# A change to a kernel

A Trainium2 kernel in raw Bass. Each change is traced through the code before it is run; then its result is given, and at the end why.

## The inputs

From the reference program:

~~~python
kernel_name = 'mk_gnn_resnorm_d1_gnn_r8_7ff9af'
~~~

The reference program's inputs, by name, type and shape:

~~~text
x: float32 [1250, 768]
src: int32 [40000]
dst: int32 [40000]
edge_type_3: int32 [40000]
L0_gnn_W1: float32 [3, 768, 768]
L0_gnn_q1: float32 [768, 4]
L0_gnn_k1: float32 [768, 4]
L0_gnn_b1: float32 [768]
L0_gnn_W2: float32 [3, 768, 768]
L0_gnn_q2: float32 [768, 1]
L0_gnn_k2: float32 [768, 1]
L0_gnn_b2: float32 [768]
~~~

## The kernel

This version passes the check below. Parts that the changes do not touch are left out, as marked.

~~~python
import itertools
from contextlib import ExitStack
import concourse.bass as bass
from concourse import mybir
P = 128
F32 = mybir.dt.float32
F32R = mybir.dt.float32r
BF16 = mybir.dt.bfloat16
I32 = mybir.dt.int32
U32 = mybir.dt.uint32
U16 = mybir.dt.uint16
ALU = mybir.AluOpType
# ... lines 13 to 15 left out
Z_EPS = 1e-16
# ... lines 17 to 22 left out
def rgat(nc, x, src, dst, etype, W1, q1, k1, b1, W2, q2, k2, b2, out):
    N, F = x.shape
# ... lines 25 to 28 left out
    KT = F // P
    NT = (N + P - 1) // P
    NP = NT * P
    U1 = 2 * R * NT
    TAIL = N - (NT - 1) * P
    RS = R * NT
# ... lines 35 to 37 left out
    HC = F // 2 + QC2
    HF = F // 2
    EP = 80
    EC = E // EP
    NW = NP // WIN
    SW = NW // 2
    WM = RS * WIN
    RUNL = RUN * P
    PADL = RUNL
# ... lines 47 to 58 stand in the diff
    assert EP * EC == E and R == 3 and H == 4 and WM * 2 <= 512 and NW <= 2 * P and HD * 2 == HF
    UNITS = [(b, t) for t0 in (0, DT) for b in range(2) for t in range(t0, t0 + DT)] + [(b, t) for b in range(2, 2 * R) for t in range(NT)]
    NU = len(UNITS)
    FIRSTU = [min(u for u, (b, t) in enumerate(UNITS) if b == b_) for b_ in range(2 * R)]
    LASTU = [max(u for u, (b, t) in enumerate(UNITS) if b == b_) for b_ in range(2 * R)]
    QKB = 3
# ... lines 65 to 71 stand in the diff
        def sb(name, shape, dt=F32):
            return ctx.enter_context(nc.sbuf_tensor(name, shape, dt))
        def sem(name):
# ... lines 75 to 83 stand in the diff
        b1b, b2b = bb[:, 0:F], bb[:, F:2 * F]
        zm = sb("zm", [P, 512], BF16)
        NMISC = max(2 * F, WM // 2 + P // 2 + KT * 2 * H + NT * (QC + R * H) + NT * R * H + 4 * NT * H + NT * QC)
        misc_at = nc.sbuf_base
        misc = sb("misc", [P, NMISC])
# ... lines 89 to 95 stand in the diff
            assert at[0] <= NMISC
            return misc[:, at[0] - n:at[0]]
        i_m = early(WM // 2).bitcast(BF16)
        i_s = early(P // 2).bitcast(BF16)
        qv1 = early(KT * 2 * H).rearrange("p (k h) -> p k h", k=KT)
# ... lines 101 to 105 left out
        qk2t = sb("qk2t", [P, NT, QC2])
# ... lines 107 to 112 left out
        ps = [ctx.enter_context(nc.psum_tensor(f"ps{i}", [P, 512], F32)) for i in range(8)]
        def cut(at, n):
            assert at + n <= ARENA, (at, n)
            return ar[:, at:at + n]
        WS = KT * F
        wslot = [cut(i * WS, WS).rearrange("p (k f) -> p k f", k=KT) for i in range(2)]
        pos = [2 * WS]
        def take(n):
            pos[0] += n
            return cut(pos[0] - n, n)
# ... lines 123 to 147 left out
        pos[0] = 2 * WS
# ... lines 149 to 154 left out
        pos[0] = 0
        NX = 5
# ... lines 157 to 159 left out
        e1_at = pos[0]
        e1 = [take(2 * DH).rearrange("p (h d) -> p h d", h=2) for _ in range(5)]
        e1 = [e1[-1]] + e1[:-1]
        assert e1_at + 4 * 2 * DH >= 2 * WS and e1_at <= WS
        hst = take(DT * HF).rearrange("p (t f) -> p t f", t=DT)
        hmn = take(DT * HF).rearrange("p (t f) -> p t f", t=DT)
        abr_at = pos[0]
        abr = take(R * 4 * DH).rearrange("p (r c d) -> p r c d", r=R, c=4)
        def take_r(name, n):
            pos[0] += -pos[0] % 8
            take(n)
# ... lines 171 to 177 stand in the diff
        NRAW, KR = 4, 2
        def fp32r(name, at, n):
            assert at + n <= ARENA
            return nc.alloc_sbuf_tensor_at(name, [P, n], F32R, offset=arena_at + at * 4)
        w2_raw = [cut(at, n).rearrange("p (k f) -> p k f", k=KT) for at, n in ((AT_A0, WS2[0]), (AT_A1, WS2[1]))]
        w2_lo = [fp32r(f"w2_lo{i}", at, n)[:, :].rearrange("p (k f) -> p k f", k=KT) for i, (at, n) in enumerate(((AT_A0, WS2[0]), (AT_A1, WS2[1])))]
        w2_hi = [fp32r(f"w2_hi{i}", at, n)[:, :].rearrange("p (k f) -> p k f", k=KT) for i, (at, n) in enumerate(((AT_B0, WS2[0]), (AT_B1, WS2[1])))]
        xt_hi = fp32r("xt_hi", AT_HI, NT * F)[:, :].rearrange("p (t k s) -> p t k s", t=NT, k=KT)
        xt_lo = nc.alloc_sbuf_tensor_at("xt_lo", [P, NT * F], F32R, offset=xT_at)[:, :].rearrange("p (t k s) -> p t k s", t=NT, k=KT)
        stg2 = [fp32r("stg2_0", AT_STG, F), nc.alloc_sbuf_tensor_at("stg2_1", [P, F], F32R, offset=b1b_at),
                nc.alloc_sbuf_tensor_at("stg2_2", [P, F], F32R, offset=misc_at)]
        stg2 = [s[:, :].rearrange("p (a f) -> p a f", a=2) for s in stg2]
        NSTG = len(stg2)
        raw2 = [cut(AT_RAW + i * KR * HF, KR * HF).rearrange("p (k f) -> p k f", k=KR) for i in range(NRAW)]
        qrow = [cut(AT_ROW, F), cut(AT_RAW + NRAW * KR * HF, F)]
        assert AT_RAW + NRAW * KR * HF + F <= AT_W
        Mk2 = cut(AT_RAW, R * NP).rearrange("p (h d) -> p h d", h=R)
        cneg2 = [misc[:, F:F + NP // 2].bitcast(BF16), cut(AT_ROW, NP // 2).bitcast(BF16), b2b[:, 0:NP // 2].bitcast(BF16)]
        NM2 = len(cneg2)
        w2p = misc[:, F + NP // 2:F + NP // 2 + 3 * KT * QC2].rearrange("p (b k c) -> p b k c", b=3, k=KT)
        assert AT_RAW + R * NP <= AT_W
        NG = 3
# ... lines 200 to 248 stand in the diff
        xr_in = [sem(f"xr_in{i}") for i in range(NX)]
        ab_in = [sem(f"ab_in{i}") for i in range(R)]
        xres_in = [sem(f"xres_in{i}") for i in range(NXR)]
        w2_in = [sem(f"w2_in{i}") for i in range(2)]
        raw_in = [sem(f"raw_in{i}") for i in range(NRAW)]
        x2_out = [sem(f"x2_out{i}") for i in range(NSTG)]
        x2_in = [sem(f"x2_in{i}") for i in range(NX2)]
# ... lines 256 to 269 left out
        CPH = KT // KR
        NDOT = 2 * R * CPH
        DOT_AT = {7 + (7 * c) // 6: c for c in range(NDOT)}
        COL_AT = max(DOT_AT) + 1
        QK_AT = FIRSTU[QKB]
# ... lines 275 to 282 stand in the diff
        RING = NX
        PAIRS = NW // 2
        PRE = 4
        WT_AT = {(i - PRE) * 7 // 3: i for i in range(PRE, R * KT)}
        WQ_AT = {p + 2: i for p, i in WT_AT.items()}
# ... lines 288 to 304 left out
        def bank1(g, i):
            return ps[(DT * g + i) % 8]
        def ht_banks(g):
            return bank1(g + 1, DT), bank1(g + 1, DT + 1)
        NB1 = 4
        def unit1_bank(u):
            return ps[2 + u % NB1]
        def wt_bank(i):
# ... lines 313 to 326 stand in the diff
            return w_in[n % 2], 16 * (n // 2 + 1)
        def used(n):
            if n < R:
                return S["wq_done"], (n + 1) * KT
            return S["t_done"], (n - R + 1) * 2 * NT
        block = ctx.enter_context(nc.Block())
        @block.sync
        def _(sp):
            for t, a in ((dsti, dst), (srci, src), (eti, etype)):
                sp.dma_start(t[0:EP, :], a.rearrange("(p c) -> p c", p=EP)).then_inc(S["edges_in"], 16)
            sp.dma_start(qv1[:, :, 0:H], q1.rearrange("(k p) h -> p k h", p=P), allow_slow_non_contiguous=True).then_inc(S["qv_in"], 16)
            sp.dma_start(qv1[:, :, H:2 * H], k1.rearrange("(k p) h -> p k h", p=P), allow_slow_non_contiguous=True).then_inc(S["qv_in"], 16)
            sp.wait_ge(S["code_ready"], 1)
            sp.dma_start(code_d[0:E].rearrange("(p c) -> p c", p=EP), code[0:EP, :]).then_inc(S["code_out"], 16)
            sp.dma_start(code_d[E:E + PADL].rearrange("(a c) -> a c", a=1), f1[0:1, 0:PADL]).then_inc(S["code_out"], 16)
            sp.wait_ge(S["x_zero"], 1)
            sp.dma_start(x_sb[:, 0:XG, :], x[0:XG * P, :].rearrange("(t p) f -> p t f", p=P)).then_inc(S["x_in"], 16)
# ... lines 344 to 349 left out
            def load_w2(b):
                if b >= 2:
                    sp.wait_ge(S["t_done"], U1 + LASTU[b - 2] + 1)
                w = W2[b // 2].rearrange("(k p) f -> p k f", p=P)[:, :, (b % 2) * HF:(b % 2 + 1) * HF]
                sp.dma_start(w2_raw[b % 2][:, :, 0:HF], w).then_inc(w2_in[b % 2], 16)
            def load_raw(c):
                r, b, k0 = c // (2 * CPH), c // CPH % 2, c % CPH * KR
                if c >= NRAW:
                    sp.wait_ge(S["dot"], 2 * KR * (c - NRAW + 1))
# ... lines 359 to 362 left out
            sp.dma_start(w_b0[:, :, 0:HF], W1[0].rearrange("(k p) f -> p k f", p=P)[:, :, 0:HF]).then_inc(S["b0_in"], 16)
# ... lines 364 to 373 left out
            for u, (b, t) in enumerate(UNITS1):
                if u == AB1_AT:
# ... lines 376 to 380 left out
                    sp.wait_ge(S["t_done"], 4 * NT)
                    for i in range(NX):
                        sp.dma_start(xring[i], xr_d[i, 0]).then_inc(xr_in[i], 16)
                sp.wait_ge(S["t_evac"], u + 1)
                sp.dma_start(xr_d[b // 2 * NT + t, b % 2], stg1[u % NS1]).then_inc(xr_out[u % NS1], 16)
                if u == 2 * NT - 1:
                    load_w(5)
# ... lines 388 to 393 stand in the diff
                    with sp.Fori(0 if g or r else 1, NT // NX) as j:
                        for i in range(NX):
                            sp.wait_ge(S["a_used"], j * NX + ((g * R + r) * NT + i + 1))
                            sp.dma_start(xring[i], xr_d[bass.ds(j * NX + (r * NT + i), 1), hp].squeeze(0)).then_inc(xr_in[i], 16)
                    sp.wait_ge(S["e_ready"], (g * R + r + 1) * NT)
                    if g + 1 < NG1:
                        load_ab1(g + 1, r)
                    elif r == 0:
                        load_w2(0)
                    elif r == R - 1:
                        load_w2(1)
            def load_ab2(g, r):
                d0, d1 = PARTS[g]
                sp.dma_start(ab2r[:, r, :, 0:d1 - d0], ab2_d[r * 2:r * 2 + 2, d0:d1].partition_broadcast(P)).then_inc(ab_in[r], 16)
# ... lines 408 to 414 stand in the diff
                else:
                    q = next(q for q in range(s - 1, -1, -1) if x2_slot(q)[0] == i)
                    sp.wait_ge(S["a_used"], RING + NST + q + 1)
# ... lines 418 to 423 stand in the diff
            for u, (b, t) in enumerate(UNITS):
                if u == AB2_AT:
                    ab_store(L2)
                    for r in range(R):
                        load_ab2(0, r)
                sp.wait_ge(S["t_evac"], U1 + u + 1)
                n = b // 2 * NT + t
                sp.dma_start(xr2_d[n][:, :, b % 2 * HF:(b % 2 + 1) * HF], stg2[u % NSTG].bitcast(F32)).then_inc(x2_out[u % NSTG], 16)
                if u == 6:
                    sp.wait_ge(S["h_tr"], 3 * NG1)
                    sp.dma_start(qrow[1], k2.rearrange("f h -> h f").broadcast_to([P, F])).then_inc(S["row_in"], 16)
                    for c in range(NRAW):
                        load_raw(c)
                for b_ in range(2, 2 * R):
                    if u == LASTU[b_ - 2]:
# ... lines 439 to 477 stand in the diff
            pool.wait_ge(S["pool_ready"], 1)
            io = dict(allow_small_or_imprecise_dtypes=True)
            nc.gpsimd.affine_select(out=ident[:, :], in_=ident[:, :], compare_op=ALU.not_equal, fill=1.0,
                                    base=0, pattern=[[-1, P]], channel_multiplier=1).then_inc(S["consts"], 1)
            nc.gpsimd.iota(wrow, [[1, NW]], base=0, channel_multiplier=0, **io).then_inc(S["consts"], 1)
            nc.gpsimd.iota(small[:, 0:2], [[SW, 2]], base=0, channel_multiplier=1, **io).then_inc(S["consts"], 1)
            nc.gpsimd.memset(onesf[:, :], 1.0).then_inc(S["consts"], 1)
            nc.gpsimd.iota(wid, [[SW, 2], [0, RUN], [1, SW]], base=0, channel_multiplier=0, **io).then_inc(S["consts"], 1)
            nc.gpsimd.iota(i_m[:, :], [[1, WM]], base=0, channel_multiplier=0, **io).then_inc(S["consts"], 1)
            nc.gpsimd.iota(i_s[:, :], [[1, P]], base=0, channel_multiplier=0, **io).then_inc(S["consts"], 1)
            nc.gpsimd.memset(zm[:, :], 0.0).then_inc(S["consts"], 1)
            pool.wait_ge(S["code_out"], 32)
            pool.wait_ge(S["row_ready"], 1)
            for s in range(2):
                nc.gpsimd.indirect_dma_start(rowb[0:SW, s, :], None, code_d[0:E].rearrange("(p c) -> p c", c=EC),
                                             bass.IndirectOffsetOnAxis(smalli[0:SW, s:s + 1], 0)).then_inc(S["rows_in"], 16)
# ... lines 494 to 501 left out
        def _(act):
            copy = ACT.Copy
            n = 0
            for t0 in range(0, NT, XG):
                for kt in range(KT):
                    w = min(XG, NT - t0) * P
                    act.wait_ge(S["x_tr"], n + 1)
                    nc.scalar.activation(xT[:, kt, t0 * P:t0 * P + w], ps[n % 2][:, 0:w], copy).then_inc(S["xt_ready"], 1)
                    n += 1
            def wq_out(i):
# ... lines 512 to 514 left out
                nc.scalar.activation(o, ps[6 + i % 2][:, 0:2 * H].rearrange("p (a h) -> p a h", a=2), copy).then_inc(S["wq_ready"], 1)
# ... lines 516 to 522 left out
            def transform_out(u):
# ... lines 524 to 526 left out
                act.wait_ge(S["t_done"], u + 1)
# ... lines 528 to 531 left out
                if b == 0:
                    nc.scalar.activation(qk1t[:, t, :], v[:, HF:HF + QC], copy)
                    nc.scalar.activation(ks1[:, t, :], v[:, HF + QC // 2:HF + QC], copy, scale=SLOPE).then_inc(S["qk_ready"], 1)
                nc.scalar.activation(o, v[:, 0:HF].rearrange("p (h c) -> p h c", h=2), copy).then_inc(S["t_evac"], 1)
            def mask1(i):
                if i == 0:
                    act.wait_ge(S["ct_final"], 1)
                    act.wait_ge(S["t_done"], NT)
                if i >= NCN:
                    act.wait_ge(S["mk_step"], (i - NCN + 1) * H)
                nc.scalar.activation(cneg[i % NCN], Ct[:, i, :], copy, bias=-BIG, scale=2 * BIG).then_inc(S["mk_cneg"], 1)
# ... lines 543 to 546 left out
            act.sem_inc(S["c_ready"], 2)
# ... lines 548 to 573 left out
            def ht_out(g, c):
# ... lines 575 to 578 left out
                nc.scalar.activation(xTt[:, dh * DT + 4, hp * 3 + c, :], b[:, 0:P], copy, bias=-1.0).then_inc(S["ht_ready"], 1)
# ... lines 580 to 582 left out
            for g in range(NG1):
                hp, dh = group1(g)
                for r in range(R):
                    act.wait_ge(ab_in[r], 16 * (g + 1))
                    for t in range(NT):
                        if g == 0 and r == 0 and t == 1:
                            act.wait_ge(S["t_done"], U1)
                        step = g * RS + r * NT + t
                        act.wait_ge(S["a_used"], step + 1)
# ... lines 592 to 601 left out
            def w2_upper(b, i):
                act.wait_ge(w2_in[b % 2], 16 * (b // 2 + 1))
                if b >= 2:
                    act.wait_ge(S["t_done"], U1 + LASTU[b - 2] + 1)
                if b == 1:
                    act.wait_ge(S["a_used"], RING + NST)
                nc.scalar.activation(w2_hi[b % 2][:, 3 * i:3 * i + 3, 0:HF], w2_raw[b % 2][:, 3 * i:3 * i + 3, 0:HF], copy).then_inc(S["w2_hi_ready"], 1)
            def xt_upper(t):
                lo, hi = t * F, (t + 1) * F - 1
                last_x = 5 if hi >= e2_at else hi // XB + 1
                if lo < e2_at:
                    act.wait_ge(S["a_used"], RING + NST - 5 + last_x)
                if hi >= e2_at and lo < e1_at:
                    act.wait_ge(S["e2_free"], NST + 2)
                if hi >= e1_at:
                    act.wait_ge(S["a_used"], RING + NST - 5 + min(5, (hi - e1_at) // (2 * DH) + 2))
                if t >= DT:
                    act.wait_ge(S["ht_ready"], 3 * NG1)
                nc.scalar.activation(xt_hi[:, t], xTt[:, t], copy).then_inc(S["xt_hi_ready"], 1)
            def unit_out(u):
                b, t = UNITS[u]
                act.wait_ge(S["t_done"], U1 + u + 1)
                if b == QKB:
                    nc.scalar.activation(qk2t[:, t, :], unit_bank(u)[:, HF:HC], copy).then_inc(S["qk2_ready"], 1)
# ... lines 626 to 629 left out
                nc.scalar.activation(stg2[u % NSTG][:, 0, :], unit_bank(u)[:, 0:HF], copy).then_inc(S["x2_hi_ready"], 1)
# ... lines 631 to 633 left out
            def mask2(i):
                t, r = i // R, i % R
                if i >= NM2:
                    act.wait_ge(S["mk2_step"], i - NM2 + 1)
                nc.scalar.activation(cneg2[i % NM2], Ct[:, r * NT + t, :], copy, bias=-BIG, scale=2 * BIG).then_inc(S["mk2_mask"], 1)
# ... lines 639 to 651 left out
            for u in range(2, NU):
# ... lines 653 to 659 left out
                if u == COL_AT:
                    act.wait_ge(S["col_sum"], 1)
                    nc.scalar.activation(w2_hi[1][:, :, HF:HC], w2p[:, 2], copy).then_inc(S["col_hi"], 1)
                if u == LASTU[QKB]:
                    act.wait_ge(S["qk2_ready"], NT)
                    nc.scalar.activation(ks2[:, :, :], qk2t[:, :, R:QC2], copy, scale=SLOPE)
                if u + 1 in MAX2:
                    for i in range(masks, MAX2[u + 1]):
                        mask2(i)
# ... lines 669 to 688 stand in the diff
                act.wait_ge(S["am_ready"], n + 1)
                if n >= NG:
                    act.wait_ge(S["a_used"], RING + NST + n - NG + 1)
                nc.scalar.activation(g_hi[n % NG][:, 0:d1 - d0], g1[n % NG][:, 0:d1 - d0], copy).then_inc(S["ah_ready"], 1)
            for g, (d0, d1) in enumerate(PARTS):
                w = d1 - d0
                for j in range(RS):
# ... lines 696 to 699 left out
                    if n >= NG:
                        act.wait_ge(S["a_ready"], NST + n - NG + 1)
                    nc.scalar.activation(g1[n % NG][:, 0:w], ab2r[:, r, 0, 0:w], ACT.Exp, bias=qk2t[:, t, R + r:R + r + 1])
                    nc.scalar.activation(g2[n % 2][:, 0:w], ab2r[:, r, 1, 0:w], ACT.Exp, bias=ks2[:, t, r:r + 1]).then_inc(S["e_ready"], 1)
# ... lines 704 to 722 stand in the diff
            pe.wait_ge(S["consts"], 8)
            pe.wait_ge(S["ranks"], 1)
            for s in range(2):
                last = mm(ps[7][0:SW, s:s + 1], G[0:EP, s * SW:(s + 1) * SW], onesf[0:EP, 0:1], start=True, stop=True)
            last.then_inc(S["ranks"], 1)
            n = 0
            for t0 in range(0, NT, XG):
                if t0 == 0:
                    pe.wait_ge(S["x_in"], 16)
# ... lines 732 to 747 left out
            def wt_transposes(i):
# ... lines 749 to 753 left out
                if i == 1:
                    pe.wait_ge(S["edi_ready"], 1)
# ... lines 756 to 759 left out
            def wq_product(i):
# ... lines 761 to 763 left out
                else:
                    pe.wait_ge(S["row_ready"], 1)
                    pe.wait_ge(S["qv_in"], 32)
# ... lines 767 to 770 left out
            def unit1_step(u, kt):
                b, t = UNITS1[u]
                if kt == 0:
                    if u == 0:
                        pe.wait_ge(S["b0_in"], 16)
# ... lines 776 to 784 left out
                if kt == KT - 1:
                    last.then_inc(S["t_done"], 1)
            def unit(u):
                b, t = UNITS[u]
                w = HC if b == QKB else HF
                if u == FIRSTU[b]:
                    pe.wait_ge(S["w2_ready"], 2 * (b + 1))
                    if b == QKB:
                        pe.wait_ge(S["col_lo"], 1)
# ... lines 794 to 799 left out
                if u >= NB2:
                    pe.wait_ge(S["t_evac"], U1 + u - NB2 + 1)
# ... lines 802 to 804 left out
                last.then_inc(S["t_done"], 1)
# ... lines 806 to 811 left out
            mm(ps[1][0:1, 0:1], small[:, 8:9], onesf[:, 0:1], start=True, stop=True).then_inc(S["flag_tot"], 1)
            pe.sem_inc(S["c_done"], 2)
# ... lines 814 to 852 left out
            def mk2_transpose(t):
                if t == 0:
                    pe.wait_ge(S["mk2_step"], RS)
                if t >= 2:
                    pe.wait_ge(S["mk2_red"], t - 1)
                for r in range(R):
                    last = nc.tensor.transpose(ps[(7, 0)[t % 2]][:, r * P:(r + 1) * P], Mk2[:, r, t * P:(t + 1) * P], ident[:, :])
                last.then_inc(S["mk2_tr"], 1)
# ... lines 861 to 881 left out
            pe.sem_inc(S["a_used"], RING)
            pe.wait_ge(S["ab_rows"], 1)
            pe.wait_ge(S["t_evac"], U1 - 1)
            for g in range(NG1):
                if g == 1:
                    pe.wait_ge(S["t_evac"], U1)
                if g >= 2:
                    pe.wait_ge(S["ht_ready"], 3 * (g - 1))
                def step(r, t, tiles):
# ... lines 891 to 903 left out
                    if tiles[-1] == DT - 1:
                        last.then_inc(S["a_used"], 1)
                step(0, 0, range(3))
                step(0, 0, range(3, DT))
                for r in range(R):
                    for t in range(NT):
                        if r == R - 1 and t in HT_AT and g:
                            h_transposes(g - 1, HT_AT.index(t))
                        if r or t:
                            step(r, t, range(DT))
            for u in range(NU):
# ... lines 915 to 917 left out
                    if 0 <= t < NT:
                        mk2_transpose(t)
                if u == AB2_AT:
                    ab_transposes(L2)
# ... lines 922 to 959 stand in the diff
            links = [0]
            def link(ins):
                links[0] += 1
                ins.then_inc(S["chain"], 1)
                dve.wait_ge(S["chain"], links[0])
            V.memset(x_sb[:, NT - 1, :], 0.0).then_inc(S["x_zero"], 1)
            V.memset(f1[0:1, 0:PADL], float(2047 * CODE_DST)).then_inc(S["chain"], 1)
            links[0] += 1
            dve.wait_ge(S["edges_in"], 48)
            link(V.scalar_tensor_tensor(tmpf[0:EP, :], eti[0:EP, :], float(CODE_TYPE), srci[0:EP, :], ALU.mult, ALU.add))
            link(V.scalar_tensor_tensor(code[0:EP, :], dsti[0:EP, :], float(CODE_DST), tmpf[0:EP, :], ALU.mult, ALU.add))
            dve.sem_inc(S["code_ready"], 1)
            dve.wait_ge(S["consts"], 8)
            link(V.tensor_scalar(wrow, wrow, float(WIN * CODE_DST), None, ALU.mult))
            link(V.tensor_scalar(small[:, 2:4], small[:, 0:2], float(WIN * CODE_DST), None, ALU.mult))
            V.tensor_scalar(G[0:EP, :], wrow[0:EP, :], code[0:EP, 0:1], None, ALU.is_gt).then_inc(S["ranks"], 1)
            dve.wait_ge(S["ranks"], 2)
            link(V.tensor_scalar(small[0:SW, 4:6], ps[7][0:SW, 0:2], -1.0, 0.0, ALU.add, ALU.max))
            V.tensor_copy(smalli[0:SW, 0:2], small[0:SW, 4:6]).then_inc(S["row_ready"], 1)
            dve.wait_ge(S["rows_in"], 32)
# ... lines 980 to 997 left out
            dve.sem_inc(S["edi_ready"], 1)
# ... lines 999 to 1008 left out
            V.tensor_copy(smalli[0:1, 4:5], ps[1][0:1, 0:1]).then_inc(S["flag_ready"], 1)
# ... lines 1010 to 1022 left out
            with dve.If(held < E):
# ... lines 1024 to 1027 left out
                dve.sem_inc(S["fb_used"], 1)
                with dve.Fori(0, NW) as w:
                    dve.sem_inc(S["fb_free"], 1)
                    V.tensor_scalar(wid_[0:EP, 0:EC], f0_[0:EP, 0:EC], float(WIN * CODE_DST), wrow[0:EP, bass.ds(w, 1)], ALU.mult, ALU.is_equal).then_inc(S["fb_c"], 1)
                    dve.wait_ge(S["fb_c"], w * 2 + 1)
                    V.scalar_tensor_tensor(mcode_[0:EP, 0:EC], f1_[0:EP, 0:EC], 1.0, wid_[0:EP, 0:EC], ALU.add, ALU.mult).then_inc(S["fb_c"], 1)
# ... lines 1034 to 1041 left out
                    V.tensor_copy(Ct[:, :, bass.ds(w * WIN, WIN)], ps[0][:, 0:WM].rearrange("p (a b) -> p a b", b=WIN)).then_inc(S["fb_evac"], 1)
                    dve.wait_ge(S["fb_evac"], w + 1)
                fb_links = links[0] - before
            with dve.Else():
                dve.sem_inc(S["chain"], fb_links)
# ... lines 1047 to 1064 left out
            def reduce1(u, t):
                i = u * NT + t
                dve.wait_ge(S["mk_tr"], i + 1)
                V.reduce_max(mk1[:, t, u, :], ps[MKB[i % 4]][:, 0:H * P].rearrange("p (c s) -> p c s", c=H), AX).then_inc(S["mk_red"], 1)
            def reduce2(t):
                dve.wait_ge(S["mk2_tr"], t + 1)
                V.reduce_max(mk2[:, t, :, 0], ps[(7, 0)[t % 2]][:, 0:R * P].rearrange("p (c s) -> p c s", c=R), AX).then_inc(S["mk2_red"], 1)
# ... lines 1072 to 1093 left out
            dve.sem_inc(S["ct_final"], 1)
# ... lines 1095 to 1129 left out
            def elu(g):
                dve.wait_ge(S["h_exp"], g + 1)
                V.scalar_tensor_tensor(hst, hst, 0.0, hmn, ALU.max, ALU.add).then_inc(S["h_ready"], 1)
# ... lines 1133 to 1145 left out
            def w2_lower(b, i):
                o = slice(3 * i, 3 * i + 3)
                dve.wait_ge(S["w2_hi_ready"], 2 * b + i + 1)
                V.tensor_tensor(w2_lo[b % 2][:, o, 0:HF], w2_raw[b % 2][:, o, 0:HF], w2_hi[b % 2][:, o, 0:HF], ALU.subtract).then_inc(S["w2_ready"], 1)
            def xt_lower(t):
                dve.wait_ge(S["xt_hi_ready"], t + 1)
                V.tensor_tensor(xt_lo[:, t], xTt[:, t], xt_hi[:, t], ALU.subtract).then_inc(S["xt_lo_ready"], 1)
            def x2_lower(u):
                dve.wait_ge(S["x2_hi_ready"], u + 1)
                V.tensor_tensor(stg2[u % NSTG][:, 1, :], unit_bank(u)[:, 0:HF], stg2[u % NSTG][:, 0, :], ALU.subtract).then_inc(S["t_evac"], 1)
            def dots(c):
                r, b, k0 = c // (2 * CPH), c // CPH % 2, c % CPH * KR
                dve.wait_ge(raw_in[c % NRAW], 16 * (c // NRAW + 1))
                for kt in range(KR):
                    for v in range(2):
                        i = 2 * KR * c + 2 * kt + v
                        if i >= 2:
                            dve.wait_ge(S["dot"], i - 1)
                        V.scalar_tensor_tensor(ps[1 + v][:, 0:HF], raw2[c % NRAW][:, kt, :], 1.0, qrow[v][:, b * HF:(b + 1) * HF], ALU.mult, ALU.mult,
                                               accum_out=w2p[:, b, k0 + kt, v * R + r:v * R + r + 1]).then_inc(S["dot"], 1)
            def maximum2(i):
                t, r = i // R, i % R
                dve.wait_ge(S["qk2_ready"], t + 1)
                dve.wait_ge(S["mk2_mask"], i + 1)
# ... lines 1170 to 1172 left out
                else:
                    dve.wait_ge(S["mk2_step"], i - R + 1)
                    last = V.scalar_tensor_tensor(Mk2[:, r, 0:N], cneg2[i % NM2][:, 0:N], k, Mk2[:, r, 0:N], ALU.min, ALU.max)
                last.then_inc(S["mk2_step"], 1)
# ... lines 1177 to 1189 left out
            for c in range(3):
                o = slice(c * P, (c + 1) * P)
                dve.wait_ge(S["h_exp"], NG1 + c)
                V.scalar_tensor_tensor(hst[:, :, o], hst[:, :, o], 0.0, hmn[:, :, o], ALU.max, ALU.add).then_inc(S["h_ready"], 1)
# ... lines 1194 to 1196 left out
            for u in range(2, NU):
# ... lines 1198 to 1202 left out
                if u in DOT_AT:
                    if DOT_AT[u] == 0:
                        dve.wait_ge(S["row_in"], 32)
                        dve.wait_ge(S["ht_ready"], 3 * NG1)
                    dots(DOT_AT[u])
                if u == COL_AT:
                    dve.wait_ge(S["dot"], 2 * KR * NDOT)
                    V.tensor_tensor(w2p[:, 2], w2p[:, 0], w2p[:, 1], ALU.add).then_inc(S["col_sum"], 1)
                    dve.wait_ge(S["col_sum"], 1)
                    dve.wait_ge(S["col_hi"], 1)
                    V.tensor_tensor(w2_lo[1][:, :, HF:HC], w2p[:, 2], w2_hi[1][:, :, HF:HC], ALU.subtract).then_inc(S["col_lo"], 1)
# ... lines 1214 to 1222 left out
            def attention2(g, j):
                d0, d1 = PARTS[g]
                w, n = d1 - d0, g * RS + j
                dve.wait_ge(S["e_ready"], NST + n + 1)
                v = g1[n % NG][:, 0:w]
                link(V.tensor_tensor(v, v, g2[n % 2][:, 0:w], ALU.max))
# ... lines 1229 to 1241 stand in the diff
                dve.wait_ge(S["ah_ready"], n + 1)
                if n >= NG:
                    dve.wait_ge(S["a_used"], RING + NST + n - NG + 1)
                V.tensor_tensor(g_lo[n % NG][:, 0:w], g1[n % NG][:, 0:w], g_hi[n % NG][:, 0:w], ALU.subtract).then_inc(S["a_ready"], 1)
# ... lines 1246 to 1252 stand in the diff
                dve.wait_ge(xres_in[m % NXR], 16 * (m // NXR + 1))
# ... lines 1254 to 1279 stand in the diff
            links[0] += 1
            dve.wait_ge(S["chain"], links[0])
            for g in range(NPART):
# ... lines 1283 to 1309 stand in the diff
    import numpy as _np
    import concourse.bacc as _bacc
    from concourse import mybir as _mybir
    from concourse.bass_utils import run_bass_kernel_spmd as _run
    nc = _bacc.Bacc("TRN2", target_bir_lowering=False, num_devices=1)
    arrays, args = {}, []
    for name in _INS:
        a = _np.ascontiguousarray(inputs[name])
        arrays[f"in_{name}"] = a
        args.append(nc.dram_tensor(f"in_{name}", a.shape, _mybir.dt.from_np(a.dtype), kind="ExternalInput").ap())
# ... lines 1320 to 1323 left out
~~~

## The check

Each version is built for the chip and then run in the instruction-level simulator with its race detector on. The run must end, and the outputs must be finite and agree with the reference within bounds. A version can fail by a data race, a semaphore race, a deadlock, NaN or inf, wrong values, a read of memory that it has not written, or a refusal by the build. The simulator fills memory that was never written with NaN and refuses most reads of bytes that still belong to an earlier tile.

## Change 1, to the kernel above

~~~diff
--- before.py
+++ after.py
@@ -47,12 +47,14 @@
     XB = 2 * (HD + 1)
     DH = NP // 2
     DT = NT // 2
-    XW = 2 * F
-    NPART = 3
-    CUTS = [(112, 112, 112, 80), (112, 112, 112, 80), (112, 112, 98, 96)]
-    NSUB = len(CUTS[0])
+    XO = 8
+    XW = 2 * (F + XO)
+    CUTS = [(128, 128, 128, 128), (128, 128, 128), (128, 128, 98)]
+    NPART = len(CUTS)
+    NS = [len(c) for c in CUTS]
+    M0 = [0] + list(itertools.accumulate(NS))
     STARTS = [0] + list(itertools.accumulate(c for cuts in CUTS for c in cuts))
-    SUBS = [[(STARTS[g * NSUB + i], STARTS[g * NSUB + i + 1]) for i in range(NSUB)] for g in range(NPART)]
+    SUBS = [[(STARTS[M0[g] + i], STARTS[M0[g] + i + 1]) for i in range(NS[g])] for g in range(NPART)]
     PARTS = [(s[0][0], s[-1][1]) for s in SUBS]
     PART = max(d1 - d0 for d0, d1 in PARTS)
     assert STARTS[-1] == N
@@ -65,7 +67,7 @@
     UNITS1 = [(b, t) for b in range(2 * R) for t in range(NT)]
     code_d = nc.dram_tensor("code_d", [E + PADL], F32).ap()
     xr_d = nc.dram_tensor("xr_d", [RS, 2, P, XB], F32).ap()
-    xr2_d = nc.dram_tensor("xr2_d", [RS, P, 2, F], F32).ap()
+    xr2_d = nc.dram_tensor("xr2_d", [RS, P, 2, F + XO], F32).ap()
     ab_d = nc.dram_tensor("ab_d", [QC, NP], F32).ap()
     ab2_d = nc.dram_tensor("ab2_d", [QC2, NP], F32).ap()
     with ExitStack() as ctx:
@@ -75,9 +77,9 @@
             return ctx.enter_context(nc.semaphore(name))
         Ct = sb("Ct", [P, RS, NP], U16)
         xT_at = nc.sbuf_base
-        xflat = sb("xT", [P, KT * NP])
-        xT = xflat[:, :].rearrange("p (k s) -> p k s", k=KT)
-        xTt = xflat[:, :].rearrange("p (t k s) -> p t k s", t=NT, k=KT)
+        xflat = sb("xT", [P, NT // 2 * XW])[:, 0:KT * NP]
+        xT = xflat.rearrange("p (k s) -> p k s", k=KT)
+        xTt = xflat.rearrange("p (t k s) -> p t k s", t=NT, k=KT)
         ident = sb("ident", [P, P])
         b1b_at = nc.sbuf_base
         bb = sb("bb", [P, 4 * XB])
@@ -89,7 +91,7 @@
         ARENA = 22456
         ar = sb("arena", [P, ARENA])
         arena_at = nc.sbuf_base - ARENA * 4
-        onesf = sb("onesf", [P, 2])
+        onesf = sb("onesf", [P, XO])
         at = [0]
         def early(n):
             at[0] += n
@@ -171,7 +173,8 @@
             return nc.alloc_sbuf_tensor_at(name, [P, n], F32R, offset=arena_at + (pos[0] - n) * 4)
         WS2 = [KT * HF, KT * HC]
         AT_W = -(-abr_at // 8) * 8
-        AT_HI, AT_STG, AT_B1, AT_A0 = 0, NT * F, NT * F + F, AT_W
+        AT_HI, AT_STG, AT_A0 = 0, NT // 2 * XW, AT_W
+        AT_B1 = AT_STG + F
         AT_RAW = AT_B1 + WS2[1]
         AT_B0, AT_A1 = AT_A0 + WS2[0], AT_A0 + 2 * WS2[0]
         AT_ROW = AT_A1 + -(-WS2[1] // 8) * 8
@@ -200,49 +203,37 @@
         pos[0] = AT_A0
         ab2r = take(R * 2 * PART).rearrange("p (r c d) -> p r c d", r=R, c=2)
         g1 = [take(PART) for _ in range(NG)]
-        g2 = [take(PART) for _ in range(2)]
         assert pos[0] <= AT_A1
         pos[0] = AT_RAW
-        zacc = [take(PART) for _ in range(2)]
-        assert pos[0] <= AT_RAW + NP
-        pos[0] = AT_RAW + NP
         g_hi = [take_r(f"g_hi{i}", PART) for i in range(NG)]
         g_lo = [take_r(f"g_lo{i}", PART) for i in range(NG)]
         assert pos[0] <= AT_W
         pos[0] = AT_A1
-        oT = take(KT * PART).rearrange("p (k d) -> p k d", k=KT)
+        g2 = [take(PART) for _ in range(2)]
+        NSUB = max(NS)
         st6 = take(NSUB * 12).rearrange("p (t s) -> p t s", t=NSUB)
         mv = small[:, 40:40 + NSUB * 2].rearrange("p (t s) -> p t s", t=NSUB)
-        xres = [cut(AT_STG + i * F, F) for i in range(NSUB)] + [b1b[:, :]] + [misc[:, i * F:(i + 1) * F] for i in range(2)]
+        xres = [cut(AT_STG + i * F, F) for i in range(4)] + [b1b] + [misc[:, i * F:(i + 1) * F] for i in range(2)]
         NXR = len(xres)
-        assert AT_STG + NSUB * F <= AT_RAW
+        assert AT_STG + 4 * F <= AT_RAW
         x2ring = []
         for i in range(NT // 2):
             x2ring.append(fp32r(f"x2a{i}", AT_HI + i * XW, XW))
             x2ring.append(nc.alloc_sbuf_tensor_at(f"x2b{i}", [P, XW], F32R, offset=xT_at + i * XW * 4))
         NX2 = len(x2ring)
-        KEPT = [5, 12, 19, 26]
-        NRING = NX2 - len(KEPT)
         def x2_slot(s):
-            g, n = s // RS, s % RS
-            if n in KEPT:
-                return NRING + KEPT.index(n), 1
-            m = g * (RS - len(KEPT)) + n - sum(k < n for k in KEPT)
-            return m % NRING, m // NRING + 1
-        LOADS = [s for s in range(NPART * RS) if s < RS or s % RS not in KEPT]
-        AFTER = {}
-        for s in LOADS:
-            if s % RS not in KEPT and x2_slot(s)[1] > 1:
-                AFTER[next(q for q in range(s - 1, -1, -1) if x2_slot(q)[0] == x2_slot(s)[0])] = s
+            return s % NX2, s // NX2 + 1
+        LOADS = list(range(NPART * RS))
+        AFTER = {s - NX2: s for s in LOADS[NX2:]}
         FIRST = [s for s in LOADS if s not in AFTER.values()]
         BANK2 = (4, 5, 6, 3)
-        names = """edi_ready ct_final b0_in x2_hi_ready am_ready ah_ready z_acc ot_act o_tr edges_in x_in qv_in bias_in consts x_zero code_ready code_out ranks row_ready rows_in
+        names = """edi_ready wide_out ct_final b0_in x2_hi_ready am_ready ah_ready o_done edges_in x_in qv_in bias_in consts x_zero code_ready code_out ranks row_ready rows_in
         off_ready runs_in run_tr flag_sum flag_tot flag_ready x_tr xt_ready wt_tr wt_ready wq_done wq_ready
         qk_ready qk2_ready oh c_done c_ready fb_built fb_used fb_done fb_free fb_c fb_evac t_done t_evac
         ones_in mk_step mk_cneg mk_tr mk_red ab_ready ab_tr ab_rows ab_out e_ready e2_free a_ready a_used
         h_sum o_sum h_lin h_exp h_ready h_tr ht_ready o_var o_std o_ready o_out chain pool_ready
         xb_ready o_norm x_rest w2_hi_ready w2_ready xt_hi_ready xt_lo_ready
-        dot col_sum col_hi col_lo mk2_mask mk2_step mk2_tr mk2_red row_in ot_dve""".split()
+        dot col_sum col_hi col_lo mk2_mask mk2_step mk2_tr mk2_red row_in""".split()
         S = {n: sem(n) for n in names}
         w_in = [sem(f"w_in{i}") for i in range(2)]
         xr_out = [sem(f"xr_out{i}") for i in range(NS1)]
@@ -275,8 +266,9 @@
         MAX2 = {u: min(RS, 3 * (u - QK_AT) // 2) for u in range(QK_AT, NU)}
         MK2_AT, MK2_N, AB2_AT = 52, 3, 57
         LAST = NPART - 1
-        OUT_AT = [2, 5, 8, 11]
-        ROWS_AT = [j + 4 for j in OUT_AT]
+        ROWS_AT, STAT_AT, BIAS_AT = 1, 3, 24
+        TILE_BANKS = ((0, 1), (2, 7), (4, 5), (6, 3))
+        TILE_PAIR = [(0, 1, 2, 3), (0, 1, 2), (3, 0, 1)]
         DEV_AT, SCALE_AT, NORM_AT, STORE_AT = 18, 19, 21, 23
         NG1 = 4
         NST = NG1 * RS
@@ -313,14 +305,14 @@
             return 4 if i % 2 == 0 else 2
         def unit_bank(u):
             return ps[BANK2[u % NB2]]
-        def row_banks(g, i):
-            return ((ps[6], ps[7]), (ps[0], ps[1]), (ps[2], ps[3]), (ps[4], ps[5]))[i if g == LAST else 0]
+        def tile_banks(g, i):
+            return [ps[b] for b in TILE_BANKS[TILE_PAIR[g][i]]]
         def group1(g):
             return g % 2, g // 2
         def store_out(sp, g, i):
             d0, d1 = SUBS[g][i]
-            sp.wait_ge(S["o_ready"], g * NSUB + i + 1)
-            sp.dma_start(out[d0:d1, :], xres[(g * NSUB + i) % NXR][0:d1 - d0, :]).then_inc(S["o_out"], 16)
+            sp.wait_ge(S["o_ready"], M0[g] + i + 1)
+            sp.dma_start(out[d0:d1, :], xres[(M0[g] + i) % NXR][0:d1 - d0, :]).then_inc(S["o_out"], 16)
         def weights(n):
             return wslot[n % 2]
         def landed(n):
@@ -388,6 +380,8 @@
             for i in range(NS1):
                 sp.wait_ge(xr_out[i], 16 * U1 // NS1)
             sp.dma_start(b1b[:, :], b1.rearrange("(a f) -> a f", a=1).broadcast_to([P, F])).then_inc(S["bias_in"], 16)
+            for a in range(2):
+                sp.dma_start(xr2_d[:, :, a, F:F + XO].rearrange("n p c -> p n c"), onesf[:, :].unsqueeze(1).broadcast_to([P, RS, XO])).then_inc(S["wide_out"], 16)
             for g in range(NG1):
                 hp, dh = group1(g)
                 for r in range(R):
@@ -408,7 +402,7 @@
             def load_x2(s):
                 i, use = x2_slot(s)
                 if s in FIRST:
-                    sp.wait_ge(S["t_done"], U1 + LASTU[4] + 2 * (i // 2) + 3)
+                    sp.wait_ge(S["t_done"], U1 + LASTU[4] + 2 + min(NT - 1, ((i // 2 + 1) * XW - 1) // F))
                     if s % NT == 0:
                         for p in range(NSTG):
                             sp.wait_ge(x2_out[p], 16 * len([u for u, (b, t) in enumerate(UNITS) if b // 2 <= s // NT and u % NSTG == p]))
@@ -418,6 +412,8 @@
                     if s < RS and s % NT == 0:
                         for p in range(NSTG):
                             sp.wait_ge(x2_out[p], 16 * len([u for u, (b, t) in enumerate(UNITS) if b // 2 <= s // NT and u % NSTG == p]))
+                if s == 0:
+                    sp.wait_ge(S["wide_out"], 32)
                 sp.dma_start(x2ring[i][:, :].bitcast(F32).rearrange("p (a f) -> p a f", a=2), xr2_d[s % RS]).then_inc(x2_in[i], 16)
             sp.wait_ge(S["e_ready"], NST)
             sp.dma_start(qrow[0], q2.rearrange("f h -> h f").broadcast_to([P, F])).then_inc(S["row_in"], 16)
@@ -439,39 +435,40 @@
                         load_w2(b_)
                 if u - 1 in DOT_AT and DOT_AT[u - 1] + NRAW < NDOT:
                     load_raw(DOT_AT[u - 1] + NRAW)
-                if u in (LASTU[4] + 2, LASTU[4] + 4, LASTU[4] + 6):
+                if u in (LASTU[4] + 3, LASTU[4] + 5, LASTU[4] + 7):
                     for s in range(2):
-                        load_x2(FIRST[u - LASTU[4] - 2 + s])
+                        load_x2(FIRST[u - LASTU[4] - 3 + s])
             sp.wait_ge(S["mk2_step"], RS)
             sp.dma_start(b2b[:, :], b2.rearrange("(a f) -> a f", a=1).broadcast_to([P, F])).then_inc(S["bias_in"], 16)
             for s in FIRST[6:]:
                 load_x2(s)
             def load_x(g, i):
                 d0, d1 = SUBS[g][i]
-                m = g * NSUB + i
+                m = M0[g] + i
                 if m >= NXR:
-                    sp.wait_ge(S["o_out"], 16 * NSUB * ((m - NXR) // NSUB + 1))
+                    sp.wait_ge(S["o_out"], 16 * NS[0])
                 sp.dma_start(xres[m % NXR][0:d1 - d0, :], x[d0:d1, :]).then_inc(xres_in[m % NXR], 16)
             for s in range(NPART * RS):
                 g, j = divmod(s, RS)
                 if s in AFTER:
                     load_x2(AFTER[s])
                 if g == 0 and 8 <= j < 8 + 2 * NXR and j % 2 == 0:
-                    load_x((j - 8) // 2 // NSUB, (j - 8) // 2 % NSUB)
-                if g and j == STORE_AT + NSUB:
-                    for m in range(NXR + (g - 1) * NSUB, min(NXR + g * NSUB, NPART * NSUB)):
-                        load_x(m // NSUB, m % NSUB)
+                    m = (j - 8) // 2
+                    load_x(0 if m < NS[0] else 1, m - (0 if m < NS[0] else NS[0]))
+                if g == LAST and j == 8:
+                    for i in range(NS[LAST]):
+                        load_x(LAST, i)
                 if j >= NT and j % NT == 0 and g < LAST:
                     sp.wait_ge(S["e_ready"], NST + g * RS + j)
                     load_ab2(g + 1, j // NT - 1)
                 if j == 0 and g:
                     sp.wait_ge(S["e_ready"], NST + g * RS)
                     load_ab2(g, R - 1)
-                if g and STORE_AT <= j < STORE_AT + NSUB:
+                if g and STORE_AT <= j < STORE_AT + NS[g - 1]:
                     store_out(sp, g - 1, j - STORE_AT)
-            for i in range(NSUB):
+            for i in range(NS[LAST]):
                 store_out(sp, LAST, i)
-            sp.wait_ge(S["o_out"], 16 * NSUB * NPART)
+            sp.wait_ge(S["o_out"], 16 * M0[NPART])
         @block.gpsimd
         def _(pool):
             nc.gpsimd.memset(ident[:, :], 0.0).then_inc(S["pool_ready"], 1)
@@ -669,20 +666,13 @@
                         masks = i + 1
                 if u == AB2_AT - 1:
                     ab_rows(L2)
-            def upper_out(g, k0, k1):
-                d0, d1 = PARTS[g]
-                act.wait_ge(S["a_used"], RING + NST + (g + 1) * RS)
-                if g:
-                    act.wait_ge(S["o_tr"], NSUB * g)
-                for k in range(k0, k1):
-                    nc.scalar.activation(oT[:, k, 0:d1 - d0], ps[k][:, 0:d1 - d0], copy).then_inc(S["ot_act"], 1)
             def deviations(g, i0, i1):
-                act.wait_ge(S["o_var"], g * NSUB + i1)
+                act.wait_ge(S["o_var"], M0[g] + i1)
                 nc.scalar.activation(mv[:, i0:i1, 1], mv[:, i0:i1, 1], ACT.Sqrt).then_inc(S["o_std"], i1 - i0)
             def normalise(g, i):
                 k = SUBS[g][i][1] - SUBS[g][i][0]
-                o = xres[(g * NSUB + i) % NXR][0:k, :]
-                act.wait_ge(S["o_norm"], g * NSUB + i + 1)
+                o = xres[(M0[g] + i) % NXR][0:k, :]
+                act.wait_ge(S["o_norm"], M0[g] + i + 1)
                 nc.scalar.activation(o, o, ACT.Identity, bias=mv[0:k, i, 0:1], scale=mv[0:k, i, 1:2]).then_inc(S["o_ready"], 1)
             def upper(n):
                 d0, d1 = PARTS[n // RS]
@@ -704,19 +694,16 @@
                     if n:
                         upper(n - 1)
                     if g:
-                        if j == 2:
-                            upper_out(g - 1, 0, KT)
                         if j == DEV_AT:
-                            deviations(g - 1, 0, NSUB)
-                        if NORM_AT <= j < NORM_AT + NSUB:
+                            deviations(g - 1, 0, NS[g - 1])
+                        if NORM_AT <= j < NORM_AT + NS[g - 1]:
                             normalise(g - 1, j - NORM_AT)
             upper(NPART * RS - 1)
-            upper_out(LAST, 0, KT // 2)
-            for i in range(NSUB):
+            for i in range(NS[LAST]):
                 deviations(LAST, i, i + 1)
                 if i:
                     normalise(LAST, i - 1)
-            normalise(LAST, NSUB - 1)
+            normalise(LAST, NS[LAST] - 1)
         @block.tensor
         def _(pe):
             mm = nc.tensor.matmul
@@ -922,38 +909,29 @@
                 unit(u)
             pe.wait_ge(S["ab_rows"], 2)
             pe.wait_ge(S["t_evac"], U1 + NU)
-            def rows_out(g, i):
-                d0, d1 = SUBS[g][i]
-                c = d0 - PARTS[g][0]
-                a, b = row_banks(g, i)
-                pe.wait_ge(S["z_acc"], (g + 1) * RS)
-                pe.wait_ge(S["ot_act"], KT * (g + 1) if g < LAST else KT * g + KT // 2)
-                if g == LAST:
-                    pe.wait_ge(S["ot_dve"], KT // 2)
-                if i and g < LAST:
-                    pe.wait_ge(S["o_sum"], g * NSUB + i)
-                mm(a[0:d1 - d0, 400:401], zacc[g % 2][:, c:c + d1 - d0], onesf[:, 0:1], start=True, stop=True)
-                for k in range(KT):
-                    last = nc.tensor.transpose((a, b)[k // 3][0:d1 - d0, (k % 3) * P:(k % 3 + 1) * P], oT[:, k, c:c + d1 - d0], ident[:, :])
-                last.then_inc(S["o_tr"], 1)
-            for g, (d0, d1) in enumerate(PARTS):
-                w = d1 - d0
+            for g in range(NPART):
                 for j in range(RS):
                     n = g * RS + j
-                    if g and j in OUT_AT:
-                        rows_out(g - 1, OUT_AT.index(j))
                     pe.wait_ge(S["a_ready"], NST + n + 1)
                     slot, use = x2_slot(n)
                     pe.wait_ge(x2_in[slot], 16 * use)
-                    hi, lo, xs = g_hi[n % NG][:, 0:w], g_lo[n % NG][:, 0:w], x2ring[slot]
-                    for k in range(KT):
+                    xs = x2ring[slot]
+                    for i, (d0, d1) in enumerate(SUBS[g]):
+                        c, k = d0 - PARTS[g][0], d1 - d0
+                        banks = tile_banks(g, i)
                         if g and j == 0:
-                            pe.wait_ge(S["ot_act"], KT * (g - 1) + k + 1)
-                        for m, (x_, a) in enumerate(((xs[:, k * P:(k + 1) * P], hi), (xs[:, k * P:(k + 1) * P], lo), (xs[:, F + k * P:F + (k + 1) * P], hi))):
-                            last = mm(ps[k][:, 0:w], x_, a, start=j == 0 and m == 0, stop=j == RS - 1 and m == 2)
-                    last.then_inc(S["a_used"], 1)
-            for i in range(NSUB):
-                rows_out(LAST, i)
+                            p = TILE_PAIR[g][i]
+                            q = max(q for q in range(g) if p in TILE_PAIR[q])
+                            pe.wait_ge(S["o_sum"], M0[q] + TILE_PAIR[q].index(p) + 1)
+                        hi, lo = (v[n % NG][:, c:c + k] for v in (g_hi, g_lo))
+                        for m, (a, x0) in enumerate(((hi, 0), (hi, F + XO), (lo, 0))):
+                            for b in range(2):
+                                wide = HF + 2 if b and x0 == 0 else HF
+                                last = mm(banks[b][0:k, 0:wide], a, xs[:, x0 + b * HF:x0 + b * HF + wide], start=j == 0 and m == 0, stop=j == RS - 1 and m == 2)
+                        if i == NS[g] - 1:
+                            last.then_inc(S["a_used"], 1)
+                        elif j == RS - 1:
+                            last.then_inc(S["o_done"], 1)
         @block.vector
         def _(dve):
             V = nc.vector
@@ -1229,13 +1207,6 @@
                 V.scalar_tensor_tensor(v, v, 1.0, Ct[:, j, d0:d1], ALU.min, ALU.mult).then_inc(S["am_ready"], 1)
                 if n:
                     lower(n - 1)
-                z = zacc[g % 2][:, 0:w]
-                dve.wait_ge(S["am_ready"], n + 1)
-                if j == 0:
-                    V.tensor_copy(z, v).then_inc(S["z_acc"], 1)
-                else:
-                    dve.wait_ge(S["z_acc"], n)
-                    V.tensor_tensor(z, z, v, ALU.add).then_inc(S["z_acc"], 1)
             def lower(n):
                 d0, d1 = PARTS[n // RS]
                 w = d1 - d0
@@ -1246,7 +1217,7 @@
             z2 = small[:, 16:16 + NSUB]
             def bias2(g, i):
                 k = SUBS[g][i][1] - SUBS[g][i][0]
-                m = g * NSUB + i
+                m = M0[g] + i
                 o = xres[m % NXR][0:k, :]
                 if m == 0:
                     dve.wait_ge(S["bias_in"], 32)
@@ -1254,26 +1225,29 @@
                 V.tensor_tensor(o, o, b2b[0:k, :], ALU.add).then_inc(S["xb_ready"], 1)
             def rows2(g, i):
                 k = SUBS[g][i][1] - SUBS[g][i][0]
-                o = xres[(g * NSUB + i) % NXR]
-                banks = row_banks(g, i)
-                dve.wait_ge(S["o_tr"], g * NSUB + i + 1)
-                link(V.tensor_scalar(z2[0:k, i:i + 1], banks[0][0:k, 400:401], Z_EPS, None, ALU.add))
+                o = xres[(M0[g] + i) % NXR]
+                banks = tile_banks(g, i)
+                if i < NS[g] - 1:
+                    dve.wait_ge(S["o_done"], M0[g] - g + i + 1)
+                else:
+                    dve.wait_ge(S["a_used"], RING + NST + (g + 1) * RS)
+                link(V.tensor_scalar(z2[0:k, i:i + 1], banks[1][0:k, HF:HF + 1], Z_EPS, None, ALU.add))
                 link(V.reciprocal(z2[0:k, i:i + 1], z2[0:k, i:i + 1]))
-                dve.wait_ge(S["xb_ready"], g * NSUB + i + 1)
+                dve.wait_ge(S["xb_ready"], M0[g] + i + 1)
                 for b in range(2):
                     last = V.scalar_tensor_tensor(o[0:k, b * HF:(b + 1) * HF], banks[b][0:k, 0:HF], z2[0:k, i:i + 1],
                                                   o[0:k, b * HF:(b + 1) * HF], ALU.mult, ALU.add)
                 last.then_inc(S["o_sum"], 1)
             def statistics(g, i):
                 k = SUBS[g][i][1] - SUBS[g][i][0]
-                dve.wait_ge(S["o_sum"], g * NSUB + i + 1)
+                dve.wait_ge(S["o_sum"], M0[g] + i + 1)
                 for b in range(2):
-                    last = V.bn_stats(st6[0:k, i, b * 6:(b + 1) * 6], xres[(g * NSUB + i) % NXR][0:k, b * HF:(b + 1) * HF])
+                    last = V.bn_stats(st6[0:k, i, b * 6:(b + 1) * 6], xres[(M0[g] + i) % NXR][0:k, b * HF:(b + 1) * HF])
                 link(last)
                 link(V.bn_aggr(mv[0:k, i, :], st6[0:k, i, :]))
                 V.tensor_scalar(mv[0:k, i, 1:2], mv[0:k, i, 1:2], LN_EPS, None, ALU.add).then_inc(S["o_var"], 1)
             def scales(g, i0, i1):
-                dve.wait_ge(S["o_std"], g * NSUB + i1)
+                dve.wait_ge(S["o_std"], M0[g] + i1)
                 link(V.reciprocal(mv[:, i0:i1, 1], mv[:, i0:i1, 1]))
                 V.scalar_tensor_tensor(mv[:, i0:i1, 0], mv[:, i0:i1, 0], -1.0, mv[:, i0:i1, 1], ALU.mult, ALU.mult).then_inc(S["o_norm"], i1 - i0)
             V.memset(mv[:, :, :], 1.0).then_inc(S["chain"], 1)
@@ -1283,27 +1257,22 @@
                 for j in range(RS):
                     attention2(g, j)
                     if g:
-                        if j + 1 in ROWS_AT:
-                            bias2(g - 1, ROWS_AT.index(j + 1))
-                        if j in ROWS_AT:
-                            rows2(g - 1, ROWS_AT.index(j))
-                            statistics(g - 1, ROWS_AT.index(j))
+                        if j == ROWS_AT:
+                            for i in range(NS[g - 1]):
+                                rows2(g - 1, i)
+                        if STAT_AT <= j < STAT_AT + NS[g - 1]:
+                            statistics(g - 1, j - STAT_AT)
                         if j == SCALE_AT:
-                            scales(g - 1, 0, NSUB)
-                    if g == LAST and RS - NSUB <= j < RS - 1:
-                        bias2(g, j - RS + NSUB)
+                            scales(g - 1, 0, NS[g - 1])
+                    if BIAS_AT <= j < BIAS_AT + NS[g]:
+                        bias2(g, j - BIAS_AT)
             lower(NPART * RS - 1)
-            dve.wait_ge(S["a_used"], RING + NST + NPART * RS)
-            for k in range(KT // 2, KT):
-                d0, d1 = PARTS[LAST]
-                V.tensor_copy(oT[:, k, 0:d1 - d0], ps[k][:, 0:d1 - d0]).then_inc(S["ot_dve"], 1)
-            bias2(LAST, NSUB - 1)
-            for i in range(NSUB):
+            for i in range(NS[LAST]):
                 rows2(LAST, i)
                 statistics(LAST, i)
                 if i:
                     scales(LAST, i - 1, i)
-            scales(LAST, NSUB - 1, NSUB)
+            scales(LAST, NS[LAST] - 1, NS[LAST])
 _INS = ["x", "src", "dst", "edge_type_3", "L0_gnn_W1", "L0_gnn_q1", "L0_gnn_k1", "L0_gnn_b1",
         "L0_gnn_W2", "L0_gnn_q2", "L0_gnn_k2", "L0_gnn_b2"]
 def kernel(**inputs):
~~~

### Trace

1. The diff, hunk by hunk.
   - Cuts: three parts of 4, 3 and 3 tiles; `XO = 8`, `XW = 2 * (F + XO)`, `M0`, `NS`.
   - `xr2_d` rows widen. `xT` grows to `NT // 2 * XW`, and `onesf` to 8 columns.
   - Arena: `AT_STG`, `AT_B1` and `AT_RAW` shift. `zacc` and `oT` go, and `g2` moves to `AT_A1`.
   - Ring: 10 plain slots, no kept ones. Semaphores: `wide_out` and `o_done` in; `z_acc`, `ot_act`, `o_tr`, `ot_dve` out.
   - `TILE_BANKS` and `TILE_PAIR` give every tile its own two banks.
   - SP: DMAs of ones, shifted first loads, new `load_x` and store schedule.
   - ACT: `upper_out` removed. PE: attention becomes the stationary operand. DVE: no z sum, and `rows2` reads z from PSUM.

2. Sizes. Both cut lists total 1250, so N=1250, NT=10, NP=1280, RS=30. The old code copied KT tiles with `k // 3` per row bank, so KT=6, F=768, HF=384. XW=1552 and PART=512. HC is HF+QC2=390, with QC2=2R=6.

3. Does the arena hold? Taking the row buffer to end at ARENA, AT_ROW=22456-768=21688, AT_A1=21688-2344=19344, and AT_W=AT_A0=19344-4608=14736. This agrees with abr_at rounded up to a multiple of 8. AT_STG=7760, AT_B1=8528, AT_RAW=8528+2340=10868.
   - Raw and row: 10868+3072+768=14708 <= 14736. Mk2: 10868+3840=14708, also within.
   - `ab2r` ends at 17808. `g1` adds 1536 and ends at 19344, exactly AT_A1, so `assert pos[0] <= AT_A1` holds with equality.
   - g_hi and g_lo: aligned start 10872, six times 512, end 13944.
   - g2 and st6: 19344+1024+48=20416, below AT_ROW. xres: 7760+3072=10832 <= 10868.

4. Does the SBUF total hold? Visible tensors per partition: Ct 76800, xT 31040, ident 512, bb 6176, zm 1024, misc at least 6144, arena 89824, onesf 32. That is 211552 bytes against about 212992 usable. `small`, `qk2t` and the tensors in the left-out lines share what remains. Growth is 320+24=344 bytes. The full sum cannot be formed, so a small risk of a build refusal stays.

5. Does moved memory meet an old owner?
   - `g2` sits on w2_raw[1] and w2_lo[1], read by PE through unit 59. ACT writes g2 only after its unit loop, and `unit_out` waits `t_done` at U1+u+1. The call itself is in left-out lines, but `x2_lower` needs its `x2_hi_ready` for every unit.
   - g_hi now covers Mk2[0]. ACT's `upper(0)` waits `am_ready` 1, which DVE gives after its mk2 reductions, and those waited for the transposes.
   - w2_hi[1] ends at 10868, before g_hi at 10872.

6. Are first ring loads early? Slot x2a[k] ends inside xt tile ((k+1)*1552-1)//768: 2, 4, 6, 8, and 10 clamped to 9. Unit (5,t) is u=50+t, done at U1+51+t. The wait is `U1 + LASTU[4] + 2 + min(...)` = U1+51+t. At u=52 SP has already waited `t_evac` U1+53, which equals the need for t=2; u=54 and 56 likewise. Slot x2b[4] ends at 7760 of xT, exactly the enlarged tensor. Closed.

7. Who writes the ones? `memset(onesf[:, :], 1.0)` covers 8 columns. PE waits `consts` 8 before all its work, and SP reaches the new DMAs after `xr_out`, which depends on that work. Destination and source are both [P, 30, 8], with the last dimension contiguous and a repeated source, which the Trainium skill's DMA page permits. The two DMAs write `F:F + XO` of both halves; unit stores write columns below F. `load_x2(0)` waits `wide_out` 32, all increments, and other loads follow it on SP. The reads of columns 768 and 769 are therefore written.

8. Ring reuse. AFTER maps q to q+10, and SP waits `a_used` RING+NST+q+1, attached to the last matmul of step q. For q=0, load 10 also waits the stores of relation 1; for q=10, load 20 waits relation 2. For q=79 the load is 89. `load_x` at j=8 overwrites stg2_0 before load 20's wait. Unit 57's store could still be reading it? SP issues both, each over 128 partitions, so both spread over the same engines. The DMA page says that when a later descriptor on one engine's queue completes, earlier reads have finished. It does not guarantee the write starts after them, but by then PE has done step 8 of attention, far later; a slight doubt stays.

9. PE operands and flags. Stationary is [128, k] with k 128 or 98; moving is [128, 384] or [128, 386]; output is 386 fp32 at most, inside one 2 KiB bank. Half 1 starts at 776=F+XO, matching the `(a f)` load. Products are hi·hi, hi·lo and lo·hi. The sums column comes from hi and lo against ones only, because `wide` needs x0==0. The first matmul per bank starts the group with the widest span, so bits of columns 384 and 385 are cleared and then set; each bank holds one group.

10. Bank handover, PE against DVE. At g=0 all eight banks are used. Unit banks 4, 5, 6, 3 are freed by `t_evac` U1+NU. Banks 7 and 0 of mk2 are freed through `ab_rows` 2, which follows all reductions. The dots in 1 and 2 precede `col_lo`.
    - g=1 waits `o_sum` 1, 2, 3 for pairs 0, 1, 2.
    - g=2: pair 3 has q=0, wait 4; pairs 0 and 1 have q=1, waits 5 and 6.
    - `rows2` waits `o_done` at M0[g]-g+i+1: 1,2,3; 4,5; 6,7. PE makes 3+2+2 increments. The last tile waits `a_used` RING+NST+30(g+1). No bank is read while PE writes it.

11. Could the g=1 boundary deadlock? PE at n=30 waits `o_sum` 1, which DVE gives after `attention2(1,1)`. That call waits `e_ready` for n=31; ACT needs `a_ready` for lower(28), already done. lower(30) waits `a_used` of step 27, and ACT's upper(30) the same. Step 29 needs lower(29), issued inside `attention2(1,0)`. Nothing there needs step 30. The g=2 boundary has the same shape.

12. xres traffic. Loads m=0..6 go at j=8..20; `bias2` runs at j=24 onward in each part, so `xb_ready` counts 1..10 in order. Loads m=7,8,9 wait `o_out` 64: part 0 makes four stores at g=1 j=23..26, and part 1's begin only at g=2 j=23, after the wait at j=8. xres_in[0] then reaches 32, as `bias2` asks. The final wait is 160 for ten stores.

13. Statistics. `o_var` reaches 4 by j=6, the deviations wait at j=18 is met, `o_std` and `o_norm` rise by 4 then 3, and normalise starts at j=21. In the last part, one-by-one calls wait 8, 9, 10. Rows 98 to 127 of mv's third column hold positive values from earlier parts, so Sqrt stays finite.

14. Removed waits. DVE's own `am_ready` wait fed the z sum only; `lower` waits `ah_ready`, which follows it. g2[0] at n=2 is safe because ACT's upper(0), run at n=1, waited `am_ready` 1.

15. Weighing. No fault follows from the printed lines. The riskiest new access is PE's reuse of banks that DVE drains, closed by `pe.wait_ge(S["o_sum"], M0[q] + TILE_PAIR[q].index(p) + 1)`. Remaining doubt is SBUF space in the hidden lines and the stg2_0 overlap. The forecast is a pass.

Verdict before the run: it passes the check (chance of passing: 86 in 100).

### Result

The version passed the check. It also gave the right result on a Trainium2 chip.

## Why change 1 passed

A near version failed with a semaphore race:

~~~text
SemaphoreRace: PE (I-8956) increments semaphore 156:a_used from 154 to 155 and is not ordered after SP (I-1238)'s wait for it >= 153, which can be met by PE (I-8903) (incremented it to 153) and also by this update: on hardware the wait may pass after either.
~~~

From that version to this one:

~~~diff
--- before.py
+++ after.py
@@ -929,7 +929,8 @@
                                 wide = HF + 2 if b and x0 == 0 else HF
                                 last = mm(banks[b][0:k, 0:wide], a, xs[:, x0 + b * HF:x0 + b * HF + wide], start=j == 0 and m == 0, stop=j == RS - 1 and m == 2)
-                        if j == RS - 1:
+                        if i == NS[g] - 1:
+                            last.then_inc(S["a_used"], 1)
+                        elif j == RS - 1:
                             last.then_inc(S["o_done"], 1)
-                    pe.sem_inc(S["a_used"], 1) if j == RS - 1 else last.then_inc(S["a_used"], 1)
         @block.vector
         def _(dve):
@@ -1227,5 +1228,8 @@
                 o = xres[(M0[g] + i) % NXR]
                 banks = tile_banks(g, i)
-                dve.wait_ge(S["o_done"], M0[g] + i + 1)
+                if i < NS[g] - 1:
+                    dve.wait_ge(S["o_done"], M0[g] - g + i + 1)
+                else:
+                    dve.wait_ge(S["a_used"], RING + NST + (g + 1) * RS)
                 link(V.tensor_scalar(z2[0:k, i:i + 1], banks[1][0:k, HF:HF + 1], Z_EPS, None, ALU.add))
                 link(V.reciprocal(z2[0:k, i:i + 1], z2[0:k, i:i + 1]))
~~~

The new layout ends a part with two signals due from PE: tile sums ready (`o_done`) and step consumed (`a_used`). It could break most easily there. In this version the last tile's matmul carries `last.then_inc(S["a_used"], 1)`, the other tiles of step 29 carry `o_done`, and `rows2` takes the last tile from `a_used` at `RING + NST + (g + 1) * RS`, which is 155 for part 0.

The near version put `o_done` on that matmul and raised `a_used` by a bare `pe.sem_inc(S["a_used"], 1)`. With RING + NST = 125, the message's 154 to 155 is step 29, and 153 is step 27. The bare increment is not tied to the completion of earlier matmuls. It could land while the semaphore stands at 152 and satisfy SP's wait for 153 before step 27 ends. SP would then refill a ring slot still being read.

The rule comes from the message and from the Trainium skill's PSUM page: an increment executed by the sequencer can fire while a matmul is in flight, so it belongs on the producing instruction. Counts agree: `o_done` gets 3+2+2 increments, and DVE waits for 1 to 3, 4 to 5 and 6 to 7.

The trace in hindsight. The forecast was right. Step 10 decided it, with the increment in step 8 "attached to the last matmul of step q"; the trace did not say why a bare increment would fail. Step 3 took the end of the row buffer as ARENA, and steps 4 and 5 lean on left-out lines. The build settles the space doubt. The overlap on `stg2_0` in step 8 drew no report from the detector, and the chip's result was right; within one ring the load's write comes after the store's earlier read, but those runs do not establish that order on hardware for packets on different engines.

To carry over. When a change gives one matmul a second signal to send, check that every count other engines wait on still rides on a matmul's completion, not on a bare `pe.sem_inc` that is ordered neither after the wait nor after the increments the wait counted, and recount both semaphores' waits.
